# A change to a kernel

A Trainium2 kernel in Tile for eight cores. Each change is traced through the code before it is run; then its result is given, and at the end why.

## The inputs

From the reference program:

~~~python
kernel_name = 'mk_adaln_d1_jaxref_r8_cb75fe'
~~~

The reference program's inputs, by name, type and shape, before any split over the cores:

~~~text
L0_attn_hidden_states: bfloat16 [16, 256, 128]
L0_attn_in_proj_w: bfloat16 [128, 512]
L0_attn_conv_w: bfloat16 [256, 4]
L0_attn_conv_b: bfloat16 [256]
L0_attn_x_proj_w: bfloat16 [256, 96]
L0_attn_dt_proj_w: bfloat16 [64, 256]
L0_attn_dt_proj_b: bfloat16 [256]
L0_attn_dt_ln_w: bfloat16 [64]
L0_attn_b_ln_w: bfloat16 [16]
L0_attn_c_ln_w: bfloat16 [16]
L0_attn_A_log: bfloat16 [256, 16]
L0_attn_D_skip: bfloat16 [256]
L0_attn_out_proj_w: bfloat16 [256, 128]
L0_attn_input_ln_w: bfloat16 [128]
L0_attn_pre_moe_ln_w: bfloat16 [128]
L0_attn_gate_w: bfloat16 [128, 512]
L0_attn_up_w: bfloat16 [128, 512]
L0_attn_down_w: bfloat16 [512, 128]
L0_ffn_w1s: bfloat16 [128, 512]
L0_ffn_w2s: bfloat16 [128, 512]
L0_ffn_w3s: bfloat16 [512, 128]
L0_ffn_W1: bfloat16 [8, 128, 512]
L0_ffn_W2: bfloat16 [8, 128, 512]
L0_ffn_W3: bfloat16 [8, 512, 128]
L0_ffn_Wg: bfloat16 [128, 8]
L0_c: bfloat16 [16, 128]
L0_wmod: bfloat16 [128, 768]
~~~

## The kernel

This version passes the check below.

~~~python
import concourse.bass as bass
import concourse.tile as tile
from concourse import mybir
F32 = mybir.dt.float32
F32R = mybir.dt.float32r
F16 = mybir.dt.float16
BF16 = mybir.dt.bfloat16
AF = mybir.ActivationFunctionType
ALU = mybir.AluOpType
NB = 2
T = 256
P = 128
NS = 16
BIG = 1.0e36
LEAD = 6
def input_shard_spec():
    ax = ("core_a", "core_b", "hbm")
    return {
        "L0_attn_hidden_states": (ax, None, None),
        "L0_c": (ax, None),
    }
def kernel(tc, ins, outs):
    nc = tc.nc
    with tc.sbuf_pool(name="const", bufs=1) as cp, \
            tc.sbuf_pool(name="work", bufs=2) as wp, \
            tc.sbuf_pool(name="scan", bufs=3) as sp, \
            tc.psum_pool(name="pm", bufs=2) as pm, \
            tc.psum_pool(name="pd", bufs=2) as pd, \
            tc.psum_pool(name="pb", bufs=2) as pb, \
            tc.psum_pool(name="pacc", bufs=2) as pacc:
        body(tc, nc, ins, outs, cp, wp, sp, pm, pd, pb, pacc)
def body(tc, nc, ins, outs, cp, wp, sp, pm, pd, pb, pacc):
    V, S, G, PE, SY = nc.vector, nc.scalar, nc.gpsimd, nc.tensor, nc.sync
    A = lambda n: ins["L0_attn_" + n]
    Fi = lambda n: ins["L0_ffn_" + n]
    out = outs[0]
    LNEXP = "natural_log_exp_and_others"
    def ctile(shape, dt, name):
        return cp.tile(shape, dt, name=name)
    def mm(shape=None, dt=F32):
        return pm.tile(shape or [P, 512], dt, tag="mm", name="mm")
    col = lambda a: a.rearrange("(p o) -> p o", o=1)
    x_tok = wp.tile([P, NB, 2 * P], BF16, tag="x1", name="x_tok", bufs=1)
    stage = wp.tile([P, 4, 512], BF16, tag="act", name="stage", bufs=1)
    win, wg0, wu0 = stage[:, 0, :], stage[:, 1, :], stage[:, 2, :]
    wd0 = stage[:, 3, :].rearrange("p (c m) -> p c m", c=4)
    vecs = ctile([P, 8], BF16, "vecs")
    cT = ctile([P, NB], BF16, "cT")
    wmod = wp.tile([P, 768], BF16, tag="zt", name="wmod", bufs=1)
    cw = ctile([P, 2, 4], BF16, "cw")
    alog = ctile([P, 2, NS], BF16, "alog")
    xpw = ctile([P, 2, 96], BF16, "xpw")
    dtw0 = ctile([64, 256], BF16, "dtw0")
    brow0 = ctile([1, 256], BF16, "brow0")
    wout0 = ctile([P, 2, P], BF16, "wout0")
    wgate0 = ctile([P, 8], BF16, "wgate0")
    Wall = ctile([P, 9, 1536], BF16, "Wall")
    V.memset(vecs[:], 0.0)
    SY.dma_start(out=x_tok[:], in_=A("hidden_states")[:, :, :].rearrange("b (p j) h -> p b (j h)", j=2))
    S.dma_start(out=cT[:], in_=ins["L0_c"][:, :].rearrange("b d -> d b"))
    S.preload_act_table_set(LNEXP)
    SY.dma_start(out=wmod[:], in_=ins["L0_wmod"][:, :])
    SY.dma_start(out=win, in_=A("in_proj_w")[:, :])
    SY.dma_start(out=cw[:], in_=A("conv_w")[:, :].rearrange("(c p) k -> p c k", p=P))
    SY.dma_start(out=vecs[:, 0:1], in_=col(A("input_ln_w")[:]))
    SY.dma_start(out=alog[:], in_=A("A_log")[:, :].rearrange("(c p) n -> p c n", p=P))
    SY.dma_start(out=vecs[:, 5:7], in_=A("conv_b")[:].rearrange("(c p) -> p c", p=P))
    SY.dma_start(out=xpw[:], in_=A("x_proj_w")[:, :].rearrange("(c p) m -> p c m", p=P))
    SY.dma_start(out=vecs[0:64, 4:5], in_=col(A("dt_ln_w")[:]))
    SY.dma_start(out=vecs[64:80, 4:5], in_=col(A("b_ln_w")[:]))
    SY.dma_start(out=vecs[96:112, 4:5], in_=col(A("c_ln_w")[:]))
    SY.dma_start(out=dtw0[:], in_=A("dt_proj_w")[:, :])
    SY.dma_start(out=brow0[:, :], in_=A("dt_proj_b")[:].rearrange("(o f) -> o f", o=1))
    SY.dma_start(out=vecs[:, 2:4], in_=A("D_skip")[:].rearrange("(c p) -> p c", p=P))
    SY.dma_start(out=wout0[:], in_=A("out_proj_w")[:, :].rearrange("(c p) m -> p c m", p=P))
    SY.dma_start(out=vecs[:, 1:2], in_=col(A("pre_moe_ln_w")[:]))
    SY.dma_start(out=wg0, in_=A("gate_w")[:, :])
    SY.dma_start(out=wu0, in_=A("up_w")[:, :])
    SY.dma_start(out=wd0, in_=A("down_w")[:, :].rearrange("(c p) m -> p c m", p=P))
    SY.dma_start(out=wgate0[:], in_=Fi("Wg")[:, :])
    SY.dma_start(out=Wall[:, 8, 1024:1536].rearrange("p (c m) -> p c m", c=4), in_=Fi("w3s")[:, :].rearrange("(c p) m -> p c m", p=P))
    SY.dma_start(out=Wall[:, 8, 0:512], in_=Fi("w1s")[:, :])
    SY.dma_start(out=Wall[:, 8, 512:1024], in_=Fi("w2s")[:, :])
    SY.dma_start(out=Wall[:, 0:8, 0:512], in_=Fi("W1")[:, :, :].rearrange("e h i -> h e i"))
    SY.dma_start(out=Wall[:, 0:8, 512:1024], in_=Fi("W2")[:, :, :].rearrange("e h i -> h e i"))
    for e in range(8):
        SY.dma_start(out=Wall[:, e, 1024:1536].rearrange("p (c m) -> p c m", c=4),
                     in_=Fi("W3")[e, :, :].rearrange("(c p) m -> p c m", p=P))
    def diag(out_ap, in_ap, n):
        G.affine_select(out=out_ap, in_=in_ap, pattern=[[0, n], [-1, P]], compare_op=ALU.is_equal,
                        fill=0.0, base=0, channel_multiplier=1)
    def rsq(src, eps, name):
        l = wp.tile([P, T], F32, tag="rsl", name=name + "l")
        S.activation(out=l[:], in_=src, func=AF.Ln, bias=eps[:])
        r = wp.tile([P, T], F32, tag="rsr", name=name + "r")
        S.activation(out=r[:], in_=l[:], func=AF.Exp, scale=-0.5)
        return r
    recv = ctile([P, NB, 8, T], BF16, "recv")
    send = ctile([P, NB, T], BF16, "send")
    onesf = ctile([P, P], F32, "onesf")
    identb = ctile([P, P], BF16, "identb")
    cent32 = ctile([P, P], F32, "cent32")
    centb = ctile([P, P], BF16, "centb")
    epsln = ctile([P, 1], F32, "epsln")
    epsr = ctile([P, 1], F32, "epsr")
    meanr = ctile([P, P], F32R, "meanr")
    wmod32 = wp.tile([P, 768], F32, tag="PT", name="wmod32", bufs=2)
    identh = ctile([P, P], F16, "identh")
    onesr = ctile([P, T], F32R, "onesr")
    vec32 = ctile([P, 8], F32, "vec32")
    ncb = ctile([P, 2], F32, "ncb")
    lnw, premoe, catw = vec32[:, 0:1], vec32[:, 1:2], vec32[:, 4:5]
    mod = ctile([P, 6, NB], F32, "mod")
    Wk = ctile([P, 4, 256], F32R, "Wk")
    Wz = ctile([P, 256], F32R, "Wz")
    xw = ctile([P, 2, P], F32R, "xw")
    blk = ctile([P, P], F32R, "blk")
    dtw = ctile([P, 256], F32R, "dtw")
    brow = ctile([P, 256], F32R, "brow")
    aneg = ctile([P, 2, NS], F32, "aneg")
    dAs = [wp.tile([P, NS + 2, P], F32R, tag="dA%d" % c, name="dA", bufs=1) for c in range(2)]
    dD = ctile([P, 2, P], F32R, "dD")
    ones16 = ctile([P, P], F16, "ones16")
    sel = ctile([P, NS, P], F16, "sel")
    wout = ctile([P, 2, P], F32R, "wout")
    wg = ctile([P, 512], F32R, "wg")
    wu = ctile([P, 512], F32R, "wu")
    wd = ctile([P, 4, P], F32R, "wd")
    wgate = ctile([P, 8], F32, "wgate")
    identf = ctile([P, P], F32, "identf")
    tri = ctile([P, P], F16, "tri")
    iotaS = ctile([P, 768], F16, "iotaS")
    iota8 = ctile([P, 8], F32, "iota8")
    gbr = ctile([P, 2, P], F32, "gbr")
    it2 = ctile([P, 2, 8], F16, "it2")
    thr = ctile([P, 3], F32, "thr")
    ce = ctile([P, 8], F32, "ce")
    ones8 = ctile([P, 8], F32, "ones8")
    mhalf = ctile([P, 2], F32, "mhalf")
    sg = ctile([P, NB], F32, "sg")
    ec = ctile([P, NB], F32, "ec")
    sc = ctile([P, NB], F32, "sc")
    wgp = [ctile([P, 8], F32, "wgp%d" % b) for b in range(NB)]
    L0 = [ctile([P, 8], F32, "L0%d" % b) for b in range(NB)]
    hns = [ctile([P, T + 4], F32R, "hn%d" % b) for b in range(NB)]
    st = [dict() for _ in range(NB)]
    zeros = ctile([P, T], BF16, "zeros")
    keep = {}
    def warm(n):
        for _ in range(n):
            PE.matmul(keep["o"], lhsT=zeros[:, 0:P], rhs=zeros[:], start=keep["start"], stop=True, skip_group_check=True)
    def setup_first():
        V.memset(zeros[:], 0.0)
        keep.update(o=pacc.tile([P, T], F32, tag="yp", name="keep")[:], start=True)
        warm(8)
        G.memset(onesf[:], 1.0)
        G.affine_select(out=identb[:], in_=onesf[:], pattern=[[-1, P]], compare_op=ALU.is_equal, fill=0.0,
                        base=0, channel_multiplier=1)
        V.memset(epsln[:], 1e-5)
        V.memset(epsr[:], 1e-6)
        V.memset(meanr[:].bitcast(F32), 1.0 / P)
        V.memset(ones16[:], 1.0)
        for b in range(NB):
            V.memset(hns[b][:, 0:4].bitcast(F32), 0.0)
        V.tensor_scalar(out=cent32[:], in0=identb[:], scalar1=-1.0 / P, scalar2=None, op0=ALU.add)
        V.tensor_copy(out=centb[:], in_=cent32[:])
        G.tensor_copy(out=wmod32[:, 0:256], in_=wmod[:, 0:256])
        G.affine_select(out=sel[:], in_=ones16[:].unsqueeze(1).to_broadcast([P, NS, P]),
                        pattern=[[-1, NS], [0, P]], compare_op=ALU.is_equal, fill=0.0, base=-96,
                        channel_multiplier=1)
    def setup_mod():
        S.activation(out=ec[:], in_=cT[:], func=AF.Exp, scale=-1.0)
        S.activation(out=ec[:], in_=ec[:], func=AF.Ln, bias=1.0)
        S.activation(out=ec[:], in_=ec[:], func=AF.Exp, scale=-1.0)
        V.tensor_tensor(out=sc[:], in0=ec[:], in1=cT[:], op=ALU.mult)
    def mod_part(ks):
        pmod = mm([P, len(ks), NB])
        for i, k in enumerate(ks):
            PE.matmul(pmod[:, i, :], lhsT=wmod32[:, k * P:(k + 1) * P], rhs=sc[:], start=True, stop=True)
        yield
        for i, k in enumerate(ks):
            if k in (1, 4):
                V.tensor_scalar(out=mod[:, k, :], in0=pmod[:, i, :], scalar1=1.0, scalar2=None, op0=ALU.add)
            else:
                V.tensor_copy(out=mod[:, k, :], in_=pmod[:, i, :])
        yield
    def setup_wk():
        V.tensor_copy(out=vec32[:, 0:1], in_=vecs[:, 0:1])
        for h in range(2):
            if h:
                yield
            pw = pd.tile([P, 2, 256], F32, tag="pd", name="pw")
            for kk in range(2):
                for c in range(2):
                    PE.matmul(pw[:, kk, c * P:(c + 1) * P],
                              lhsT=cw[:, c, h * 2 + kk:h * 2 + kk + 1].to_broadcast([P, P]),
                              rhs=identb[:], start=True, stop=True)
            for kk in range(2):
                V.scalar_tensor_tensor(out=Wk[:, h * 2 + kk, :], in0=pw[:, kk, :], scalar=lnw, in1=win[:, 0:256],
                                       op0=ALU.mult, op1=ALU.mult)
        yield
        V.tensor_scalar(out=Wz[:], in0=win[:, 256:512], scalar1=lnw, scalar2=None, op0=ALU.mult)
    def setup_an():
        S.activation(out=aneg[:], in_=alog[:], func=AF.Exp)
        G.tensor_scalar(out=aneg[:], in0=aneg[:], scalar1=-1.0, scalar2=None, op0=ALU.mult)
        an2 = aneg[:].rearrange("p c n -> p (c n)")
        for i in range(0, 32, 8):
            diag(dAs[i // NS][:, i % NS:i % NS + 8, :], an2[:, i:i + 8].unsqueeze(2).to_broadcast([P, 8, P]), 8)
    def setup_b():
        V.memset(xw[:].bitcast(F32), 0.0)
        V.memset(dtw[:].bitcast(F32), 0.0)
        V.memset(brow[:].bitcast(F32), 0.0)
        V.memset(onesr[:].bitcast(F32), 1.0)
        V.memset(blk[:].bitcast(F32), 0.0)
        V.memset(blk[0:64, 0:64].bitcast(F32), 1.0 / 64)
        V.memset(blk[64:80, 64:80].bitcast(F32), 1.0 / 16)
        V.memset(blk[96:112, 96:112].bitcast(F32), 1.0 / 16)
        V.tensor_copy(out=vec32[:, 5:7], in_=vecs[:, 5:7])
        V.tensor_scalar(out=ncb[:], in0=vecs[:, 5:7], scalar1=-1.0, scalar2=None, op0=ALU.mult)
        V.tensor_copy(out=vec32[:, 4:5], in_=vecs[:, 4:5])
        V.tensor_copy(out=xw[:, :, 0:80], in_=xpw[:, :, 0:80])
        V.tensor_copy(out=xw[:, :, 96:112], in_=xpw[:, :, 80:96])
        V.tensor_copy(out=dtw[0:64, :], in_=dtw0[:])
        V.tensor_copy(out=brow[0:1, :], in_=brow0[:])
        V.tensor_copy(out=identh[:], in_=identb[:])
    def setup_late():
        V.tensor_copy(out=vec32[:, 1:4], in_=vecs[:, 1:4])
        diag(dD[:], vec32[:, 2:4].unsqueeze(2).to_broadcast([P, 2, P]), 2)
        V.tensor_copy(out=wout[:], in_=wout0[:])
        V.tensor_scalar(out=wg[:], in0=wg0, scalar1=premoe, scalar2=None, op0=ALU.mult)
        V.tensor_scalar(out=wu[:], in0=wu0, scalar1=premoe, scalar2=None, op0=ALU.mult)
        V.tensor_copy(out=wd[:], in_=wd0)
        V.tensor_copy(out=wgate[:], in_=wgate0[:])
        V.memset(ones8[:], 1.0)
        V.memset(mhalf[:], -0.5)
        yield
        yield from mod_part((2, 3, 4, 5))
        yield
        for k in (2, 5):
            V.tensor_scalar(out=sg[:], in0=mod[:, k, :], scalar1=0.0, scalar2=2.0, op0=ALU.is_ge, op1=ALU.mult)
            V.scalar_tensor_tensor(out=mod[:, k, :], in0=mod[:, k, :], scalar=-1.0, in1=mod[:, k, :], op0=ALU.mult, op1=ALU.max)
            V.tensor_scalar(out=mod[:, k, :], in0=mod[:, k, :], scalar1=0.25, scalar2=None, op0=ALU.max)
            V.scalar_tensor_tensor(out=mod[:, k, :], in0=sg[:], scalar=-1.0, in1=mod[:, k, :], op0=ALU.add, op1=ALU.mult)
        yield
        yield
        gws = []
        for b in range(NB):
            gw = wp.tile([P, 8], F32, tag="gw", name="gw")
            V.tensor_scalar(out=gw[:], in0=wgate[:], scalar1=mod[:, 4, b:b + 1], scalar2=None, op0=ALU.mult)
            gws.append(gw)
        yield
        pw = mm([P, 2, 2, 8])
        for b in range(NB):
            PE.matmul(pw[:, b, 0, :], lhsT=cent32[:], rhs=gws[b][:], start=True, stop=True)
            PE.matmul(pw[:, b, 1, :], lhsT=mod[:, 3, b:b + 1].to_broadcast([P, P]), rhs=wgate[:], start=True, stop=True)
        yield
        for b in range(NB):
            V.tensor_copy(out=wgp[b][:], in_=pw[:, b, 0, :])
            V.tensor_copy(out=L0[b][:], in_=pw[:, b, 1, :])
        yield
    def setup_pool():
        G.affine_select(out=identf[:], in_=onesf[:], pattern=[[-1, P]], compare_op=ALU.is_equal, fill=0.0,
                        base=0, channel_multiplier=1)
        G.affine_select(out=tri[:], in_=ones16[:], pattern=[[1, P]], compare_op=ALU.is_gt, fill=0.0,
                        base=0, channel_multiplier=-1)
        G.iota(iotaS[:, 0:512].rearrange("p (e r) -> p e r", e=8), pattern=[[256, 8], [1, 64]], base=0, channel_multiplier=0,
               allow_small_or_imprecise_dtypes=True)
        G.iota(iotaS[:, 512:768], pattern=[[1, 256]], base=512, channel_multiplier=0, allow_small_or_imprecise_dtypes=True)
        G.iota(it2[:], pattern=[[0, 2], [2, 8]], base=0, channel_multiplier=0, allow_small_or_imprecise_dtypes=True)
        G.iota(iota8[:], pattern=[[1, 8]], base=0, channel_multiplier=0, allow_small_or_imprecise_dtypes=True)
        G.iota(thr[:], pattern=[[64, 3]], base=64, channel_multiplier=0, allow_small_or_imprecise_dtypes=True)
        G.iota(ce[:], pattern=[[-64, 8]], base=448, channel_multiplier=0, allow_small_or_imprecise_dtypes=True)
    def pre_a(b):
        d = st[b]
        pt = mm([P, T])
        for j in range(2):
            PE.matmul(pt[:, j::2], lhsT=x_tok[:, b, j * P:(j + 1) * P], rhs=identb[:], start=True, stop=True)
        xT = ctile([P, T], BF16, "xT%d" % b)
        S.copy(out=xT[:], in_=pt[:])
        yield
        pxc = pb.tile([P, T], F32, tag="pb", name="pxc")
        PE.matmul(pxc[:], lhsT=centb[:], rhs=xT[:], start=True, stop=True)
        sq = wp.tile([P, T], F32R, tag="sq", name="sq")
        S.activation(out=sq[:], in_=pxc[:], func=AF.Square)
        yield
        pv = mm([P, T])
        PE.matmul(pv[:], lhsT=meanr[:], rhs=sq[:], start=True, stop=True)
        r = rsq(pv[:], epsln, "ln1")
        yield
        h0 = wp.tile([P, T], F32, tag="h0", name="h0")
        V.scalar_tensor_tensor(out=h0[:], in0=pxc[:], scalar=mod[:, 1, b:b + 1], in1=r[:], op0=ALU.mult, op1=ALU.mult)
        sq2 = wp.tile([P, T], F32R, tag="sq", name="sq2")
        S.activation(out=sq2[:], in_=h0[:], func=AF.Square, bias=mod[:, 0, b:b + 1])
        d["h0"] = h0
        yield
        pv2 = mm([P, T])
        PE.matmul(pv2[:], lhsT=meanr[:], rhs=sq2[:], start=True, stop=True)
        r2 = rsq(pv2[:], epsr, "rms1")
        yield
        hn = hns[b]
        V.scalar_tensor_tensor(out=hn[:, 4:T + 4], in0=h0[:], scalar=mod[:, 0, b:b + 1], in1=r2[:], op0=ALU.add, op1=ALU.mult)
        d.update(xT=xT, hn=hn)
        yield
    def make_hT(b):
        d = st[b]
        d["hT"] = ctile([P, T], F32, "hT%d" % b)
        G.tensor_scalar(out=d["hT"][:], in0=d["h0"][:], scalar1=mod[:, 0, b:b + 1], scalar2=None, op0=ALU.add)
    def in_proj(b):
        d = st[b]
        pxs = mm([P, 2, T]) if b else pd.tile([P, 2, T], F32, tag="pd", name="pxs")
        for c in range(2):
            for k in range(4):
                PE.matmul(pxs[:, c, :], lhsT=Wk[:, k, c * P:(c + 1) * P], rhs=d["hn"][:, k + 1:k + 1 + T],
                          start=(k == 0), stop=(k == 3))
        d["pxs"] = pxs
    def x_silu(b):
        d = st[b]
        xs = ctile([P, 2, T], F32R, "xs%d" % b)
        for c in range(2):
            S.activation(out=xs[:, c, :], in_=d["pxs"][:, c, :], func=AF.Silu, bias=vec32[:, 5 + c:6 + c])
        d["xs"] = xs
    def z_proj(b):
        pz = mm([P, 2, T]) if b else pd.tile([P, 2, T], F32, tag="pd", name="pz")
        for c in range(2):
            PE.matmul(pz[:, c, :], lhsT=Wz[:, c * P:(c + 1) * P], rhs=st[b]["hn"][:, 4:T + 4], start=True, stop=True)
        st[b]["pz"] = pz
    def z_silu(b):
        zs = ctile([P, 2, T], F32, "zs%d" % b)
        S.activation(out=zs[:], in_=st[b]["pz"][:], func=AF.Silu)
        st[b]["zs"] = zs
    def sigm(t):
        S.activation(out=t, in_=t, func=AF.Ln, bias=1.0)
        S.activation(out=t, in_=t, func=AF.Exp, scale=-1.0)
    def pre_b1():
        d = st[1]
        in_proj(1)
        xs = ctile([P, 2, T], F32R, "xs1")
        e = wp.tile([P, 2, T], F32, tag="sgg", name="ex")
        for c in range(2):
            S.activation(out=e[:, c, :], in_=d["pxs"][:, c, :], func=AF.Exp, scale=-1.0, bias=ncb[:, c:c + 1])
        yield
        yield
        sigm(e[:])
        yield
        yield
        yield
        for c in range(2):
            V.scalar_tensor_tensor(out=xs[:, c, :], in0=d["pxs"][:, c, :], scalar=vec32[:, 5 + c:6 + c], in1=e[:, c, :],
                                   op0=ALU.add, op1=ALU.mult)
        d["xs"] = xs
        yield
        x_proj(1)
        yield
        yield
    def pre_z1():
        d = st[1]
        z_proj(1)
        e = wp.tile([P, 2, T], F32, tag="sgg", name="ez")
        S.activation(out=e[:], in_=d["pz"][:], func=AF.Exp, scale=-1.0)
        yield
        yield
        sigm(e[:])
        yield
        yield
        yield
        zs = ctile([P, 2, T], F32, "zs1")
        V.tensor_tensor(out=zs[:], in0=d["pz"][:], in1=e[:], op=ALU.mult)
        d["zs"] = zs
        yield
    def x_proj(b):
        d = st[b]
        pp = pacc.tile([P, T], F32, tag="yp", name="pp")
        for c in range(2):
            PE.matmul(pp[:], lhsT=xw[:, c, :], rhs=d["xs"][:, c, :], start=(c == 0), stop=(c == 1))
        sq3 = wp.tile([P, T], F32R, tag="sq", name="sq3")
        S.activation(out=sq3[:], in_=pp[:], func=AF.Square)
        d.update(pp=pp, sq3=sq3)
    def pre_c(b):
        d = st[b]
        pv3 = mm([P, T])
        PE.matmul(pv3[:], lhsT=blk[:], rhs=d["sq3"][:], start=True, stop=True)
        r3 = rsq(pv3[:], epsr, "rms2")
        yield
        if b:
            yield
            yield
        pn = wp.tile([P, T], F32R, tag="pn", name="pn", bufs=1)
        V.scalar_tensor_tensor(out=pn[:], in0=d["pp"][:], scalar=catw, in1=r3[:], op0=ALU.mult, op1=ALU.mult)
        pnh = ctile([P, T], F16, "pnh%d" % b)
        V.tensor_copy(out=pnh[:], in_=pn[:])
        d["pnh"] = pnh
        dt = ctile([P, 2, T], F32R, "dt%d" % b)
        uT = ctile([P, 2, 2, P], F16, "uT%d" % b)
        d.update(dt=dt, uT=uT, dB={}, a={}, Cb={}, pn=pn)
        yield
    def pre_dt(b, cs):
        d = st[b]
        while "pn" not in d:
            yield
            yield
        pn, pnh, dt, uT = d["pn"], d["pnh"], d["dt"], d["uT"]
        for c in cs:
            pdt = mm([P, T])
            PE.matmul(pdt[:], lhsT=dtw[:, c * P:(c + 1) * P], rhs=pn[:], start=True, stop=False)
            PE.matmul(pdt[:], lhsT=brow[:, c * P:(c + 1) * P], rhs=onesr[:], start=False, stop=True)
            if c == 0:
                pbt = pm.tile([P, 2, P], F16, tag="mm", name="pbt")
                for j in range(2):
                    PE.transpose(pbt[:, j, :], pnh[:, j * P:(j + 1) * P], identh[:])
            sgd = wp.tile([P, T], F32, tag="sgd", name="sgd")
            S.activation(out=sgd[:], in_=pdt[:], func=AF.Abs)
            S.activation(out=sgd[:], in_=sgd[:], func=AF.Exp, scale=-1.0)
            S.activation(out=sgd[:], in_=sgd[:], func=AF.Ln, bias=1.0)
            yield
            if c == 0:
                BT = wp.tile([P, 2, NS], F16, tag="BT", name="BT")
                V.tensor_copy(out=BT[:], in_=pbt[:, :, 64:80])
                d["BT"] = BT
            yield
            yield
            u = wp.tile([P, T], F16, tag="u", name="u")
            V.scalar_tensor_tensor(out=dt[:, c, :], in0=pdt[:], scalar=0.0, in1=sgd[:], op0=ALU.max, op1=ALU.add)
            V.tensor_tensor(out=u[:], in0=dt[:, c, :], in1=d["xs"][:, c, :], op=ALU.mult)
            V.memset(dt[:, c, 0:1].bitcast(F32), BIG)
            yield
            put = pm.tile([P, 2, P], F16, tag="mm", name="put")
            for j in range(2):
                PE.transpose(put[:, j, :], u[:, j * P:(j + 1) * P], identh[:])
            S.copy(out=uT[:, :, c, :], in_=put[:])
            d["ready"] = c
            yield
            yield
    def build_dB(b, i):
        d = st[b]
        q, j = divmod(i, 2)
        t = sp.tile([P, 4, P], F16, tag="dB", bufs=12, name="dB")
        col = d["BT"][:, j, q * 4:(q + 1) * 4].unsqueeze(2).to_broadcast([P, 4, P])
        diag(t[:], col, 4)
        d["dB"][q, j] = t
    def front(b, u):
        d = st[b]
        c, q = divmod(u, 8)
        pa = pd.tile([P, 2, T], F32, tag="pd", name="pa")
        for i in range(2):
            PE.matmul(pa[:, i, :], lhsT=dAs[c][:, q * 2 + i, :], rhs=d["dt"][:, c, :], start=True, stop=True)
        a = sp.tile([P, 2 * T], F32, tag="a", bufs=LEAD + 2, name="a")
        S.activation(out=a[:], in_=pa[:].rearrange("p n t -> p (n t)"), func=AF.Exp)
        d["a"][u] = a
        if c == 0:
            pc = pd.tile([P, 2, T], F32, tag="pd", name="pc")
            for i in range(2):
                PE.matmul(pc[:, i, :], lhsT=sel[:, q * 2 + i, :], rhs=d["pnh"][:], start=True, stop=True)
            Cb = sp.tile([P, 2, T], F16, tag="Cb", bufs=9, name="Cb")
            S.copy(out=Cb[:], in_=pc[:])
            d["Cb"][q] = Cb
    def drive(b, u):
        d = st[b]
        c, q = divmod(u, 8)
        pbb = pb.tile([P, 2, T], F32, tag="pb", name="pbb")
        for j in range(2):
            PE.matmul(pbb[:, :, j * P:(j + 1) * P], lhsT=d["uT"][:, j, c, :],
                      rhs=d["dB"][q // 2, j][:, (q % 2) * 2:(q % 2) * 2 + 2, :], start=True, stop=True)
        d["pbb", u] = pbb
    def scan(b, u):
        d = st[b]
        q = u % 8
        hs = sp.tile([P, 2 * T], F16, tag="hs", bufs=4, name="hs")
        V.tensor_tensor_scan(out=hs[:], data0=d["a"][u][:], data1=d["pbb", u][:].rearrange("p n t -> p (n t)"), initial=0.0,
                             op0=ALU.mult, op1=ALU.add)
        hc = sp.tile([P, 2, T], F16, tag="hc", bufs=3, name="hc")
        eng = V if (u == 15 and b == 1) or (b == 0 and u % 4 == 3) else G
        eng.tensor_tensor(out=hc[:], in0=hs[:].rearrange("p (n t) -> p n t", n=2), in1=d["Cb"][q][:], op=ALU.mult)
        d["hc", u] = hc
    def collect(b, u):
        d = st[b]
        c, q = divmod(u, 8)
        if u == 0:
            d["yp"] = pacc.tile([P, 2, T], F32, tag="yp", name="yp")
            d["y2"] = ctile([P, 2, T], F32R, "y2%d" % b)
        yp, hc = d["yp"], d["hc", u]
        if q == 0:
            PE.matmul(yp[:, c, :], lhsT=dD[:, c, :], rhs=d["xs"][:, c, :], start=True, stop=False, skip_group_check=True)
        for i in range(2):
            PE.matmul(yp[:, c, :], lhsT=identh[:], rhs=hc[:, i, :], start=False, stop=(q == 7 and i == 1), skip_group_check=True)
    def gate(b, c):
        d = st[b]
        V.tensor_tensor(out=d["y2"][:, c, :], in0=d["yp"][:, c, :], in1=d["zs"][:, c, :], op=ALU.mult)
    def ff(b):
        d = st[b]
        fh = d["yp"][:, 0, :]
        ft = d["yp"][:, 1, :].rearrange("p (j h) -> p j h", j=2)
        d["fh"] = fh
        def acc(o, l, r, start=False, stop=False):
            PE.matmul(o, lhsT=l, rhs=r, start=start, stop=stop, skip_group_check=True)
        fpool, ftag = (pb, "pb") if b else (pm, "mm")
        def bank(shape):
            return fpool.tile(shape, F32, tag=ftag, name="fbank")
        def hot(n):
            if b:
                warm(n)
        acc(fh, identf[:], d["hT"][:])
        yield
        y2 = d["y2"]
        for c in range(2):
            acc(fh, wout[:, c, :], y2[:, c, :])
        sq = wp.tile([P, T], F32R, tag="sq", name="sq")
        S.activation(out=sq[:], in_=fh, func=AF.Square)
        hot(2)
        yield
        yield
        pv = bank([P, T])
        PE.matmul(pv[:], lhsT=meanr[:], rhs=sq[:], start=True, stop=True)
        r = rsq(pv[:], epsr, "rms3")
        hot(5)
        yield
        hn = wp.tile([P, T], F32R, tag="hn2", name="hn2", bufs=1)
        V.tensor_tensor(out=hn[:], in0=fh, in1=r[:], op=ALU.mult)
        act = wp.tile([P, 4, T], F32R, tag="act", name="act", bufs=1)
        yield
        def ffn(w):
            res = []
            for q in range(2):
                pg = mm([P, 2, T]) if b and w is wu and q == 0 else bank([P, 2, T])
                for i in range(2):
                    k = q * 2 + i
                    PE.matmul(pg[:, i, :], lhsT=w[:, k * P:(k + 1) * P], rhs=hn[:], start=True, stop=True)
                res.append(pg)
            return res
        S.preload_act_table_set("silu_and_others")
        pgs = ffn(wg)
        sgs = []
        for q in range(2):
            sgg = wp.tile([P, 2, T], F32, tag="sgg", name="sgg")
            S.activation(out=sgg[:], in_=pgs[q][:], func=AF.Silu)
            sgs.append(sgg)
        S.preload_act_table_set("gelu_and_others" if b else LNEXP)
        hot(2)
        yield
        yield
        pus = ffn(wu)
        yield
        for q in range(2):
            V.tensor_tensor(out=act[:, q * 2:q * 2 + 2, :], in0=pus[q][:], in1=sgs[q][:], op=ALU.mult)
        yield
        for k in range(4):
            acc(fh, wd[:, k, :], act[:, k, :])
        yield
        x1 = wp.tile([P, T], F32, tag="x1", name="x1", bufs=1)
        V.scalar_tensor_tensor(out=x1[:], in0=fh, scalar=mod[:, 2, b:b + 1], in1=d["xT"][:], op0=ALU.mult, op1=ALU.add)
        yield
        pl = bank([P, 2, 8])
        for j in range(2):
            acc(ft[:, j, :], x1[:, j::2], identf[:], start=(j == 0))
        for j in range(2):
            PE.matmul(pl[:, j, :], lhsT=x1[:, j::2], rhs=wgp[b][:], start=True, stop=True)
        yield
        bs = wp.tile([P, 2, 6], F32, tag="bs", name="bs")
        ba = wp.tile([P, 2, 2], F32, tag="ba", name="ba")
        for j in range(2):
            V.bn_stats(out=bs[:, j, :], in_=ft[:, j, :])
        for j in range(2):
            V.bn_aggr(out=ba[:, j, :], in_=bs[:, j, :])
        ve = wp.tile([P, 2], F32, tag="ve", name="ve")
        V.tensor_scalar(out=ve[:], in0=ba[:, :, 1], scalar1=1e-5, scalar2=None, op0=ALU.add)
        r2 = wp.tile([P, 2], F32, tag="r2", name="r2")
        G.tensor_tensor(out=r2[:], in0=ve[:], in1=mhalf[:], op=ALU.pow)
        yield
        yield
        lg = wp.tile([P, 2, 8], F32, tag="lg", name="lg")
        mx = wp.tile([P, 2, 8], F32, tag="mx", name="mx")
        ix = wp.tile([P, 2, 8], mybir.dt.uint32, tag="ix", name="ix")
        xh = wp.tile([P, 2, P], F16, tag="xh", name="xh")
        for j in range(2):
            V.scalar_tensor_tensor(out=lg[:, j, :], in0=pl[:, j, :], scalar=r2[:, j:j + 1], in1=L0[b][:],
                                   op0=ALU.mult, op1=ALU.add)
        for j in range(2):
            V.max(out=mx[:, j, :], in_=lg[:, j, :])
        for j in range(2):
            V.max_index(out=ix[:, j, :], in_max=mx[:, j, :], in_values=lg[:, j, :])
        oh = wp.tile([P, 2, 8], F16, tag="oh", name="oh")
        V.tensor_tensor(out=oh[:], in0=iota8[:].unsqueeze(1).to_broadcast([P, 2, 8]), in1=ix[:, :, 0:1].to_broadcast([P, 2, 8]),
                        op=ALU.is_equal)
        for j in range(2):
            V.tensor_scalar(out=xh[:, j, :], in0=ft[:, j, :], scalar1=ba[:, j, 0:1], scalar2=r2[:, j:j + 1],
                            op0=ALU.subtract, op1=ALU.mult)
        ixf = wp.tile([P, 2, 1], F32, tag="ixf", name="ixf")
        V.tensor_copy(out=ixf[:], in_=ix[:, :, 0:1])
        d.update(xh=xh, acc=acc, ft=ft)
        yield
        pr = bank([P, 3, 8])
        acc(pr[:, 0:2, :], ones16[:], it2[:], start=True)
        acc(pr[:, 0:2, :], tri[:], oh[:])
        acc(pr[:, 1, :], ones16[:], oh[:, 0, :], stop=True)
        acc(pr[:, 2, :], ones16[:], oh[:, 0, :], start=True)
        acc(pr[:, 2, :], ones16[:], oh[:, 1, :], stop=True)
        yield
        t1 = wp.tile([P, 2, 8], F32, tag="t1", name="t1")
        ph = wp.tile([P, 2, 1], F32, tag="ph", name="ph")
        Pm = wp.tile([P, 2, 768], F16, tag="Pm", name="Pm")
        for j in range(2):
            V.scalar_tensor_tensor(out=t1[:, j, :], in0=pr[:, j, :], scalar=1.0, in1=oh[:, j, :], op0=ALU.mult, op1=ALU.mult,
                                   accum_out=ph[:, j, :])
        gtt = wp.tile([P, 8, 3], F32, tag="gtt", name="gtt")
        V.tensor_tensor(out=gtt[:], in0=pr[:, 2, :].unsqueeze(2).to_broadcast([P, 8, 3]),
                        in1=thr[:].unsqueeze(1).to_broadcast([P, 8, 3]), op=ALU.is_gt)
        for j in range(2):
            V.tensor_scalar(out=Pm[:, j, 0:512], in0=iotaS[:, 0:512], scalar1=ph[:, j, :], scalar2=None, op0=ALU.is_equal)
        d.update(Pm=Pm)
        yield
        nbk = wp.tile([P, 8, 1], F32, tag="nbk", name="nbk")
        V.tensor_reduce(out=nbk[:], in_=gtt[:], axis=mybir.AxisListType.X, op=ALU.add)
        nb2 = nbk[:].rearrange("p e o -> p (e o)")
        rk = wp.tile([P, 2, 1], F32, tag="rk", name="rk")
        V.scalar_tensor_tensor(out=rk[:], in0=ixf[:], scalar=-256.0, in1=ph[:], op0=ALU.mult, op1=ALU.add)
        t3 = wp.tile([P, 2, 1], F32, tag="t3", name="t3")
        V.scalar_tensor_tensor(out=t3[:], in0=ixf[:], scalar=-192.0, in1=ph[:], op0=ALU.mult, op1=ALU.add)
        inc = wp.tile([P, 8], F32, tag="inc", name="inc")
        V.tensor_tensor_scan(out=inc[:], data0=ones8[:], data1=nb2, initial=0.0, op0=ALU.mult, op1=ALU.add)
        dl = wp.tile([P, 8], F32, tag="dl", name="dl")
        V.tensor_tensor(out=dl[:], in0=inc[:], in1=nb2, op=ALU.subtract)
        le = wp.tile([P, 3, 8], F32, tag="le", name="le")
        V.tensor_tensor(out=le[:], in0=inc[:].unsqueeze(1).to_broadcast([P, 3, 8]),
                        in1=iota8[:, 0:3].unsqueeze(2).to_broadcast([P, 3, 8]), op=ALU.is_le)
        yield
        V.scalar_tensor_tensor(out=dl[:], in0=dl[:], scalar=64.0, in1=ce[:], op0=ALU.mult, op1=ALU.add)
        ef = wp.tile([P, 3], F32, tag="ef", name="ef")
        V.tensor_reduce(out=ef[:].unsqueeze(2), in_=le[:], axis=mybir.AxisListType.X, op=ALU.add)
        t2 = wp.tile([P, 2, 8], F32, tag="t2", name="t2")
        V.tensor_tensor(out=t2[:], in0=oh[:], in1=dl[:].unsqueeze(1).to_broadcast([P, 2, 8]), op=ALU.mult)
        ei = wp.tile([P, 3], mybir.dt.int32, tag="ei", name="ei")
        V.tensor_scalar(out=ei[:], in0=ef[:], scalar1=7.0, scalar2=None, op0=ALU.min)
        dd = wp.tile([P, 2, 1], F32, tag="dd", name="dd")
        V.tensor_reduce(out=dd[:], in_=t2[:], axis=mybir.AxisListType.X, op=ALU.add)
        V.scalar_tensor_tensor(out=dd[:], in0=rk[:], scalar=64.0, in1=dd[:], op0=ALU.is_ge, op1=ALU.mult)
        pos = wp.tile([P, 2, 1], F32, tag="pos", name="pos")
        V.tensor_tensor(out=pos[:], in0=t3[:], in1=dd[:], op=ALU.add)
        for j in range(2):
            V.tensor_scalar(out=Pm[:, j, 512:768], in0=iotaS[:, 512:768], scalar1=pos[:, j, :], scalar2=None, op0=ALU.is_equal)
        d.update(Po=1, ei=ei)
        yield
    def moe_shared(b):
        d = st[b]
        acc, ft, xh = d["acc"], d["ft"], d["xh"]
        g2, sb, gb = mod[:, 4, b:b + 1], mod[:, 3, b:b + 1], mod[:, 5, b:b + 1]
        spool, stag = (pb, "pb") if b else (pd, "pd")
        def sbank(shape):
            return spool.tile(shape, F32, tag=stag, name="sbank")
        pxt = sbank([P, T])
        for j in range(2):
            PE.matmul(pxt[:, j * P:(j + 1) * P], lhsT=xh[:, j, :], rhs=identh[:], start=True, stop=True)
        h2 = wp.tile([P, T], F16, tag="h2", name="h2", bufs=1)
        S.activation(out=h2[:], in_=pxt[:], func=AF.Identity, scale=g2, bias=sb)
        if b == 0:
            pgb = sbank([P, 2, P])
            for i in range(2):
                PE.matmul(pgb[:, i, :], lhsT=mod[:, 5, i:i + 1].to_broadcast([P, P]), rhs=identf[:], start=True, stop=True)
            S.activation(out=gbr[:], in_=pgb[:], func=AF.Copy)
        yield
        yield
        gs = wp.tile([P, 4, T], BF16, tag="gs", name="gs", bufs=1)
        for q in range(2):
            p1 = sbank([P, 2, T])
            for i in range(2):
                k = (q * 2 + i) * P
                PE.matmul(p1[:, i, :], lhsT=Wall[:, 8, k:k + P], rhs=h2[:], start=True, stop=True)
            ge = wp.tile([P, 2, T], F16, tag="ge", name="ge")
            S.activation(out=ge[:], in_=p1[:], func=AF.Gelu)
            p2 = sbank([P, 2, T])
            for i in range(2):
                k = 512 + (q * 2 + i) * P
                PE.matmul(p2[:, i, :], lhsT=Wall[:, 8, k:k + P], rhs=h2[:], start=True, stop=True)
            yield
            V.tensor_tensor(out=gs[:, q * 2:q * 2 + 2, :], in0=p2[:], in1=ge[:], op=ALU.mult)
            yield
        pzs = sbank([P, T])
        for k in range(4):
            PE.matmul(pzs[:], lhsT=Wall[:, 8, 1024 + k * P:1024 + (k + 1) * P], rhs=gs[:, k, :], start=(k == 0), stop=(k == 3))
        zsT = wp.tile([P, T], F16, tag="zsT", name="zsT", bufs=1)
        S.activation(out=zsT[:], in_=pzs[:], func=AF.Copy, scale=gb)
        yield
        yield
        for j in range(2):
            acc(ft[:, j, :], zsT[:, j * P:(j + 1) * P], identh[:])
        yield
        yield
    def moe_permute(b):
        d = st[b]
        while "Pm" not in d:
            yield
            yield
        xh, Pm = d["xh"], d["Pm"]
        g2, sb = mod[:, 4, b:b + 1], mod[:, 3, b:b + 1]
        xs = wp.tile([P, 704], F16, tag="xsl", name="xsl", bufs=2)
        d["xs2"] = xs
        def part(lo, hi):
            ps = pb.tile([P, hi - lo], F32, tag="pb", name="ps") if b else mm([P, hi - lo])
            for j in range(2):
                PE.matmul(ps[:], lhsT=xh[:, j, :], rhs=Pm[:, j, lo:hi], start=(j == 0), stop=(j == 1))
            S.activation(out=xs[:, lo:hi], in_=ps[:], func=AF.Identity, scale=g2, bias=sb)
        for h in range(2):
            part(h * 256, h * 256 + 256)
        yield
        yield
        while "Po" not in d:
            yield
            yield
        _, eid = nc.values_load_multi_w_load_instructions(
            d["ei"][0:1, :], engines=[mybir.EngineType.SP], min_val=0, max_val=7,
            skip_runtime_bounds_check_because="the count of experts is clamped to 7 when it is written")
        d["Wo"] = wp.tile([P, 3, 1536], BF16, tag="dA%d" % b, name="Wo", bufs=1)
        for i in range(3):
            SY.dma_start(out=d["Wo"][:, i:i + 1, :], in_=Wall[:, bass.ds(eid[i], 1), :])
        part(512, 704)
        yield
        yield
    def moe_experts(b):
        d = st[b]
        acc, ft, Pm, xs = d["acc"], d["ft"], d["Pm"], d["xs2"]
        PT = wp.tile([P, 6, T], F16, tag="PT", name="PT", bufs=2)
        z = wp.tile([P, 6, P], F16, tag="z", name="z", bufs=2)
        gus, pks, ges, ups = {}, {}, {}, {}
        NE = 11
        def wsl(e, W, k):
            o = W * 512 + k * P
            return Wall[:, e, o:o + P] if e < 8 else d["Wo"][:, e - 8, o:o + P]
        def copy(o, i):
            if "aside" in keep:
                S.activation(out=o, in_=i, func=AF.Copy)
            else:
                V.tensor_copy(out=o, in_=i)
        def zbank():
            if "zp" not in keep:
                keep["zp"] = mm([P, 2, 2, P])
            return keep["zp"][:, b, :, :]
        def third(e):
            h = e % 2 * 64
            for k in range(4):
                PE.matmul(zbank()[h:h + 64, e // 2 % 2, :], lhsT=gus[e][:, k, :], rhs=wsl(e, 2, k), start=(k == 0), stop=(k == 3),
                          skip_group_check=True)
        def gate_out(e):
            s0 = e // 4 * 2
            gbb = gbr[:, b, :].unsqueeze(1)
            if e == 10:
                V.tensor_tensor(out=z[:, 4, :], in0=zbank()[:, 0, :], in1=gbr[:, b, :], op=ALU.mult)
                V.tensor_tensor(out=z[0:64, 5, :], in0=zbank()[0:64, 1, :], in1=gbr[0:64, b, :], op=ALU.mult)
            else:
                V.tensor_tensor(out=z[:, s0:s0 + 2, :], in0=zbank(), in1=gbb.to_broadcast([P, 2, P]), op=ALU.mult)
        def back(e):
            for s in ((4, 5) if e == 10 else (e // 4 * 2, e // 4 * 2 + 1)):
                n = 64 if s == 5 else P
                for j in range(2):
                    acc(ft[:, j, :], PT[0:n, s, j * P:(j + 1) * P], z[0:n, s, :], stop=(s == 5 and j == 1))
        def finish(e):
            gus[e] = wp.tile([P, 4, 64], F16, tag="gu", name="gu", bufs=4)
            if e in ups:
                G.tensor_tensor(out=gus[e][:], in0=ups[e][:], in1=ges[e][:], op=ALU.mult)
            else:
                V.tensor_tensor(out=gus[e][:], in0=pks[e][:, 1, :, :], in1=ges[e][:], op=ALU.mult)
        ppt = None
        for e in range(NE):
            xe = xs[:, e * 64:(e + 1) * 64]
            pool, tag = (pb, "pb") if b and ("live" in keep or e % 4 >= 2) else (pd, "pd")
            pk = pool.tile([P, 2, 4, 64], F32, tag=tag, name="pk")
            for m in range(2):
                for k in range(4):
                    PE.matmul(pk[:, m, k, :], lhsT=wsl(e, m, k), rhs=xe, start=True, stop=True)
            ge = wp.tile([P, 4, 64], F16, tag="ge2", name="ge2", bufs=4)
            S.activation(out=ge[:], in_=pk[:, 0, :, :], func=AF.Gelu)
            pks[e], ges[e] = pk, ge
            if "aside" in keep:
                ups[e] = wp.tile([P, 4, 64], F16, tag="up", name="up", bufs=3)
                S.activation(out=ups[e][:], in_=pk[:, 1, :, :], func=AF.Copy)
            if e >= 2:
                third(e - 2)
            if e in (2, 6):
                h = e // 4
                ppt = mm([P, 3, T], F16)
                for s in range(3):
                    for j in range(2):
                        PE.transpose(ppt[:, s, j * P:(j + 1) * P], Pm[:, j, (h * 3 + s) * P:(h * 3 + s + 1) * P], identh[:])
            if e == 7:
                back(3)
            yield
            if e >= 1:
                finish(e - 1)
            if e in (5, 9):
                gate_out(e - 2)
            if e in (2, 6):
                copy(PT[:, h * 3:h * 3 + 3, :], ppt[:])
            yield
        third(9)
        yield
        finish(10)
        yield
        back(7)
        third(10)
        yield
        gate_out(10)
        yield
        back(10)
        yield
        V.tensor_copy(out=send[:, b, :], in_=ft.rearrange("p j h -> p (j h)"))
        yield
    def chain(*gens):
        for g in gens:
            yield from g
    def take(g, n=1):
        for _ in range(n):
            keep["odd", id(g)] = not keep.get(("odd", id(g)), False)
            if next(g, 0) == 0:
                return False
        return True
    with tc.manual_schedule(engines={mybir.EngineType.Activation, mybir.EngineType.PE, mybir.EngineType.DVE, mybir.EngineType.Pool}):
        setup_first()
        p0, p1, wk, late = pre_a(0), pre_a(1), setup_wk(), setup_late()
        take(p0)
        take(p1)
        warm(1)
        take(p0)
        take(p1)
        setup_mod()
        warm(1)
        take(p0)
        warm(2)
        for _ in mod_part((0, 1)):
            pass
        take(p1)
        setup_an()
        take(p0)
        take(p1)
        take(wk)
        warm(2)
        take(p0)
        take(wk)
        take(p1)
        S.preload_act_table_set("silu_and_others")
        warm(3)
        take(p0)
        in_proj(0)
        take(wk)
        take(p1)
        G.tensor_copy(out=wmod32[:, 256:768], in_=wmod[:, 256:768])
        make_hT(0)
        make_hT(1)
        setup_pool()
        setup_b()
        x_silu(0)
        z_proj(0)
        warm(2)
        z_silu(0)
        x_proj(0)
        S.preload_act_table_set(LNEXP)
        take(late)
        c0 = chain(pre_c(0), pre_dt(0, (0,)))
        take(c0)
        take(late)
        take(c0)
        warm(1)
        take(late)
        take(c0, 2)
        for i in range(8):
            build_dB(0, i)
        take(c0, 2)
        take(c0)
        front(0, 0)
        drive(0, 0)
        take(c0)
        front(0, 1)
        nf, nb = 2, 0
        first = chain(pre_b1(), pre_c(1), pre_dt(1, (0,)))
        others = chain(pre_dt(0, (1,)), pre_z1(), pre_dt(1, (1,)), late)
        ff0 = ff(0)
        m0 = None
        def can_front():
            return nf < min(32, g + LEAD + 1) and st[nf // 16].get("ready", -1) >= nf % 16 // 8
        def fill():
            nonlocal m0
            if g < 16:
                if g >= 1:
                    take(first)
                take(others)
                return
            if g == 16:
                for _ in first:
                    pass
                for _ in others:
                    pass
                return
            take(ff0)
            if nf == 32 and "xh" in st[0]:
                if m0 is None:
                    S.preload_act_table_set("gelu_and_others")
                    m0 = chain(moe_shared(0), moe_permute(0), moe_experts(0))
                take(m0)
        for g in range(32):
            if g + 1 < 32:
                drive(*divmod(g + 1, 16))
            early = nf - g < 4
            if early and can_front():
                front(*divmod(nf, 16))
                nf += 1
            if not early:
                fill()
                if can_front():
                    front(*divmod(nf, 16))
                    nf += 1
            if g >= 2 and g != 17:
                collect(*divmod(g - 2, 16))
            if g == 16:
                collect(0, 15)
            if g in (11, 27):
                if g == 27:
                    f1 = ff(1)
                take(f1 if g == 27 else ff0)
            if early:
                fill()
            scan(*divmod(g, 16))
            if g in (9, 25):
                gate(g // 16, 0)
            if g == 16:
                gate(0, 1)
            while "BT" in st[1] and nb < min(8, (g - 8) * 2):
                build_dB(1, nb)
                nb += 1
            fill()
            if nf % 16 >= 8 and can_front():
                front(*divmod(nf, 16))
                nf += 1
        collect(1, 14)
        collect(1, 15)
        gate(1, 1)
        keep.update(o=st[0]["fh"], start=False)
        for _ in ff0:
            pass
        S.preload_act_table_set(LNEXP)
        if m0 is None:
            m0 = chain(moe_shared(0), moe_permute(0), moe_experts(0))
        if keep.get(("odd", id(m0))):
            take(m0)
        keep["aside"] = True
        take(f1, 8)
        take(m0, 2)
        take(f1, 2)
        take(m0, 2)
        take(f1, 2)
        take(m0, 2)
        take(f1, 2)
        s1, p1, e1 = moe_shared(1), moe_permute(1), moe_experts(1)
        take(f1)
        take(s1, 2)
        take(m0, 2)
        take(f1)
        take(p1, 2)
        take(s1)
        while take(f1):
            pass
        del keep["aside"]
        take(s1)
        keep["live"] = True
        def pair():
            if "live" in keep and not take(m0, 2):
                del keep["live"]
        pair()
        take(e1, 2)
        pair()
        while take(p1, 2):
            pass
        while take(e1, 2):
            pair()
            take(s1)
        while take(s1):
            pass
    with tc.collective(replica_groups=[list(range(8))], shared_outs=[recv[:]], sems=2) as cc:
        for b in range(NB):
            cc.remote_dma_broadcast_einops(recv[:, b, :, :], send[:, b, :], remote_sem=cc.sems[b], repeat="R p f -> S p R f")
        for b in range(NB):
            cc.wait_inc(cc.sems[b], 16, acquire=[recv[:, b, :, :]])
            SY.dma_start(out=out[:, :, :].rearrange("(r b) (p j) h -> b p r (j h)", b=NB, j=2)[b], in_=recv[:, b, :, :])
~~~

## The check

Each version is built for the chip and then run in the instruction-level simulator with its race detector on. The run must end, and the outputs must be finite and agree with the reference within bounds. A version can fail by a data race, a semaphore race, a deadlock, NaN or inf, wrong values, a read of memory that it has not written, or a refusal by the build. The simulator fills memory that was never written with NaN and refuses most reads of bytes that still belong to an earlier tile. Tile gives a tile its slot at its first write; tiles of one tag take their slots in the order in which the code first writes them, while other ready work may be reordered; a deadlock over slots is found when the kernel is built. The race detector takes semaphore waits and drains, with what follows from them, as order. Queue order serves between TensorE's matmuls and transposes, except in the row-tile case below; on another engine it does not order a compute instruction's write after an earlier compute instruction's read, whatever the distance. It also counts as data races, when nothing orders them, two engines on one PSUM bank and 32-partition quadrant, reads included; two matmuls from different row tiles of one tiling mode into one bank and quadrant; and two Pool instructions in which different Q7 cores both read or both write the same 16 partitions, the cores being counted from each operand's start partition. A wait on an engine's compute instruction covers its earlier compute instructions. Most reads of SBUF or PSUM bytes last written under another tensor's name are refused, padding included.

## Change 1, to the kernel above

~~~diff
--- before.py
+++ after.py
@@ -131,7 +131,7 @@
     tri = ctile([P, P], F16, "tri")
     iotaS = ctile([P, 768], F16, "iotaS")
     iota8 = ctile([P, 8], F32, "iota8")
-    gbr = ctile([P, 2, P], F32, "gbr")
+    gbr = ctile([P, P], F32, "gbr")
     it2 = ctile([P, 2, 8], F16, "it2")
     thr = ctile([P, 3], F32, "thr")
     ce = ctile([P, 8], F32, "ce")
@@ -651,9 +651,8 @@
         h2 = wp.tile([P, T], F16, tag="h2", name="h2", bufs=1)
         S.activation(out=h2[:], in_=pxt[:], func=AF.Identity, scale=g2, bias=sb)
         if b == 0:
-            pgb = sbank([P, 2, P])
-            for i in range(2):
-                PE.matmul(pgb[:, i, :], lhsT=mod[:, 5, i:i + 1].to_broadcast([P, P]), rhs=identf[:], start=True, stop=True)
+            pgb = sbank([P, P])
+            PE.matmul(pgb[:], lhsT=mod[:, 5, 1:2].to_broadcast([P, P]), rhs=identf[:], start=True, stop=True)
             S.activation(out=gbr[:], in_=pgb[:], func=AF.Copy)
         yield
         yield
@@ -730,28 +729,48 @@
                 V.tensor_copy(out=o, in_=i)
         def zbank():
             if "zp" not in keep:
-                keep["zp"] = mm([P, 2, 2, P])
-            return keep["zp"][:, b, :, :]
+                keep["zp"] = mm([P, 2, 256])
+            return keep["zp"][:, b, :]
+        def swapped(e):
+            return b == 1 and e >= 8
         def third(e):
-            h = e % 2 * 64
+            if swapped(e):
+                h, o = e % 2 * 64, e // 2 % 2 * P
+                for k in range(4):
+                    PE.matmul(zbank()[h:h + 64, o:o + P], lhsT=gus[e][:, k, :], rhs=wsl(e, 2, k), start=(k == 0), stop=(k == 3),
+                              skip_group_check=True)
+                return
+            o = e % 4 * 64
             for k in range(4):
-                PE.matmul(zbank()[h:h + 64, e // 2 % 2, :], lhsT=gus[e][:, k, :], rhs=wsl(e, 2, k), start=(k == 0), stop=(k == 3),
+                PE.matmul(zbank()[:, o:o + 64], lhsT=wsl(e, 2, k), rhs=gus[e][:, k, :], start=(k == 0), stop=(k == 3),
                           skip_group_check=True)
+            if e in (3, 7, 10):
+                n = e % 4 * 64 + 64
+                d["zt"] = sp.tile([P, 2 * T], F16, tag="hs", bufs=4, name="zt")
+                S.activation(out=d["zt"][:, 0:n], in_=zbank()[:, 0:n], func=AF.Copy, scale=mod[:, 5, b:b + 1])
+        def slots(e):
+            return [(s, min(P, 704 - s * P)) for s in range(e // 4 * 2, e // 4 * 2 + 2)]
+        def flip(e):
+            if not swapped(e):
+                d["pz"] = mm([P, 2, P], F16)
+                for s, n in slots(e):
+                    PE.transpose(d["pz"][0:n, s % 2, :], d["zt"][:, s % 2 * P:s % 2 * P + n], identh[:])
         def gate_out(e):
-            s0 = e // 4 * 2
-            gbb = gbr[:, b, :].unsqueeze(1)
-            if e == 10:
-                V.tensor_tensor(out=z[:, 4, :], in0=zbank()[:, 0, :], in1=gbr[:, b, :], op=ALU.mult)
-                V.tensor_tensor(out=z[0:64, 5, :], in0=zbank()[0:64, 1, :], in1=gbr[0:64, b, :], op=ALU.mult)
-            else:
-                V.tensor_tensor(out=z[:, s0:s0 + 2, :], in0=zbank(), in1=gbb.to_broadcast([P, 2, P]), op=ALU.mult)
+            if e != 10:
+                s0 = e // 4 * 2
+                copy(z[:, s0:s0 + 2, :], d["pz"][:])
+                return
+            for s, n in slots(e):
+                if swapped(e):
+                    V.tensor_tensor(out=z[0:n, s, :], in0=zbank()[0:n, s % 2 * P:s % 2 * P + P], in1=gbr[0:n, :], op=ALU.mult)
+                else:
+                    V.tensor_copy(out=z[0:n, s, :], in_=d["pz"][0:n, s % 2, :])
         def back(e):
-            for s in ((4, 5) if e == 10 else (e // 4 * 2, e // 4 * 2 + 1)):
-                n = 64 if s == 5 else P
+            for s, n in slots(e):
                 for j in range(2):
                     acc(ft[:, j, :], PT[0:n, s, j * P:(j + 1) * P], z[0:n, s, :], stop=(s == 5 and j == 1))
         def finish(e):
-            gus[e] = wp.tile([P, 4, 64], F16, tag="gu", name="gu", bufs=4)
+            gus[e] = wp.tile([P, 4, 64], F16, tag="gu", name="gu", bufs=5)
             if e in ups:
                 G.tensor_tensor(out=gus[e][:], in0=ups[e][:], in1=ges[e][:], op=ALU.mult)
             else:
@@ -768,25 +787,30 @@
             S.activation(out=ge[:], in_=pk[:, 0, :, :], func=AF.Gelu)
             pks[e], ges[e] = pk, ge
             if "aside" in keep:
-                ups[e] = wp.tile([P, 4, 64], F16, tag="up", name="up", bufs=3)
+                ups[e] = sp.tile([P, 4, 64], F16, tag="Cb", name="up", bufs=9)
                 S.activation(out=ups[e][:], in_=pk[:, 1, :, :], func=AF.Copy)
             if e >= 2:
                 third(e - 2)
-            if e in (2, 6):
-                h = e // 4
-                ppt = mm([P, 3, T], F16)
+            if e in (2, 5):
+                h = e // 5
+                ppt = pb.tile([P, 3, T], F16, tag="pb", name="ppt") if b == 0 and h == 0 else mm([P, 3, T], F16)
                 for s in range(3):
                     for j in range(2):
                         PE.transpose(ppt[:, s, j * P:(j + 1) * P], Pm[:, j, (h * 3 + s) * P:(h * 3 + s + 1) * P], identh[:])
+            if e in (6, 10):
+                flip(e - 3)
             if e == 7:
                 back(3)
             yield
             if e >= 1:
                 finish(e - 1)
-            if e in (5, 9):
-                gate_out(e - 2)
-            if e in (2, 6):
-                copy(PT[:, h * 3:h * 3 + 3, :], ppt[:])
+            if e in (6, 10):
+                gate_out(e - 3)
+            if e in (2, 5):
+                if h == 0:
+                    V.tensor_copy(out=PT[:, 0:3, :], in_=ppt[:])
+                else:
+                    copy(PT[:, 3:6, :], ppt[:])
             yield
         third(9)
         yield
@@ -794,6 +818,9 @@
         yield
         back(7)
         third(10)
+        yield
+        yield
+        flip(10)
         yield
         gate_out(10)
         yield
@@ -938,11 +965,15 @@
         if keep.get(("odd", id(m0))):
             take(m0)
         keep["aside"] = True
-        take(f1, 8)
-        take(m0, 2)
+        take(f1, 7)
+        take(m0, 3)
+        take(f1)
+        take(m0)
         take(f1, 2)
         take(m0, 2)
-        take(f1, 2)
+        take(f1)
+        take(m0, 2)
+        take(f1)
         take(m0, 2)
         take(f1, 2)
         s1, p1, e1 = moe_shared(1), moe_permute(1), moe_experts(1)
@@ -951,18 +982,17 @@
         take(m0, 2)
         take(f1)
         take(p1, 2)
-        take(s1)
+        take(m0, 2)
         while take(f1):
             pass
         del keep["aside"]
-        take(s1)
+        take(s1, 2)
         keep["live"] = True
         def pair():
             if "live" in keep and not take(m0, 2):
                 del keep["live"]
         pair()
         take(e1, 2)
-        pair()
         while take(p1, 2):
             pass
         while take(e1, 2):
~~~

### Trace

1. The hunks in order.
- `gbr` shrinks from [P,2,P] to [P,P] F32.
- `moe_shared(0)` fills it with one matmul from `mod[:, 5, 1:2]`; `pgb` (tag "pd") is [P,P].
- `zbank` becomes [P,2,256] F32, still 2 KiB, tag "mm".
- `third` has two forms. The usual form swaps the operands and writes all 128 partitions by 64 columns, then ScalarE writes `zt` (pool `sp`, tag "hs"). The old form stays for b=1, e>=8.
- `flip` transposes `zt` into a new "mm" tile `pz`. `gate_out` copies it into `z`, and `back` uses `slots`.
- "gu" goes from 4 to 5 bufs; `up` moves to tag "Cb" (9).
- `ppt` is built at e=2 and e=5, the first for b=0 in "pb". `flip` runs at e=6 and 10, and two yields plus `flip(10)` enter the tail.
- The final takes are reordered and one `pair()` goes.

2. Is `gbr` right with one row? The matmul gives out[m,n] = sum over k of mod[k,5,1]·identf[k,n] = mod[n,5,1], the gate of b=1 on every partition. Its only reader is `gate_out` under `swapped(e)`, which needs b == 1. Closed.

3. Shapes of `third`. `lhsT=wsl(e, 2, k)` is [128 i, 128 m] and `rhs=gus[e][:, k, :]` is [128 i, 64], so the output [128,64] is the transposed z, in columns 0, 64, 128, 192 for e%4 = 0..3. BF16 weights against an F16 moving operand already occur in `p1` of `moe_shared`. After e=3 and 7, n=256; after e=10, n=192. The gate now lies along partitions, so `scale=mod[:, 5, b:b + 1]` is the correct [P,1] operand.

4. Could a `start` clear an open group? The Trainium skill says `first_mm` clears bits, not data, over the bank and the written quadrants. Each `third` issues its four matmuls together on PE, where the schedule is manual, so no other group in this bank is open between k=0 and k=3. Finished columns keep their data.

5. Slot arithmetic. `slots(3)` = (0,128),(1,128); `slots(7)` = (2,128),(3,128); `slots(10)` = (4,128),(5,64). `flip(10)` for b=0 reads `zt` columns 0:128 and 128:192, all within the 192 written, into `pz[0:128,0]` and `pz[0:64,1]`; `gate_out` copies exactly those. Transposes of even, aligned 128-element F16 runs meet the skill's pairing rule for 2-byte output. For b=1, e=8 and 9 fill partitions 0:64 and 64:128 of columns 0:128, and e=10 fills partitions 0:64 of columns 128:256; the reads match.

6. Where does each generator stand after the main loop? `nf` equals g+7 from g=10 on, so it reaches 32 at g=25, between that trip's two fills. `m0` gets one take at g=25 and two in each of 26..31: 13. Shared plus permute yield 10+4 = 14 times, so the odd flag is set and one extra take brings `m0` to the end of permute. `f1` is at its first yield.

7. New take order, with expert halves as a/b.
- `f1` runs to yield 8, which writes `pus`: q=0 in "mm", q=1 in "pb".
- `m0` runs 0a, 0b, 1a, touching only "pd".
- `f1` yield 9 reads `pus`; `m0` 1b; `f1` 10, 11.
- `m0` 2a, 2b; `f1` 12; `m0` 3; `f1` 13; `m0` 4; `f1` 14, 15, 16.
- `s1` two takes; `m0` 5; `f1` 17; `p1` two; `m0` 6; the rest of `f1`.
- `aside` ends; `s1` two; `m0` 7; `e1` 0; `p1` ends.
- Loop trip i: `e1` i, then `m0` 7+i through trip 3, then `m0`'s tail.

8. Does "mm" (two slots) lock up? `zp` first appears at `m0` 2a and holds one slot to the end. The other slot serves these pairs:
- `ppt` 5a, read 5b.
- `pz` 6a, read 6b.
- `e1` `ppt` 2a/2b.
- `m0` `pz` 10a/10b.
- `e1` `ppt` 5a/5b.
- `e1` `pz` 6a/6b.
- `m0` tail `flip(10)`/`gate_out(10)`.
- `e1` `pz` 10a/10b.

The tail has yields after `third(9)`, `finish(10)`, `third(10)`, the blank one, and `flip(10)`, so trip 6 takes the flip and the gate together. Every pair falls inside one two-step take, and `pus` q=0 is read at yield 9, before 2a. No pair overlaps another.

9. "pb" (two slots). `ppt` of b=0 is written 2a and read 2b by `V.tensor_copy`; `pl` comes only at `f1` 12. Then `pl`, `pr` with `pxt`, and `ps` follow, each pair fitting. In the loop, trip 1 leaves `pk` of e1=1 and `p2` of q=1 live, and trip 2 writes `pk` of e1=2 before the last read of either in code. Could that cycle? `finish(1)` on VectorE needs only the older `pk` and its `ge`, and the VectorE work ahead of it does not need the new `pk`. So it runs while PE waits and frees a slot. `pzs` in trip 3 finds one slot free.

10. `pk` of b=0 stays in "pd" while b=1 stays in "pb" under "live". `m0`'s longer tail ends at trip 7 and "live" drops in trip 8, with `e1` still at expert 8. `e1` 9 then takes "pd" and 10 takes "pb"; each has room.

11. Reused SBUF tags. `up` is 512 B in a 1024 B "Cb" slot; `Cb`'s readers are the `hc` multiplies, all issued before the first `up`. `zt` has the shape of `hs`; five are made over four slots, and the first is finished at `flip(3)` long before the fifth. "gu" at 5 covers at most a few pending tiles per stream, each read by the next `third`. Space shrinks: -1536 for `up`, -512 for `gbr`, +512 for "gu".

12. Is data ready for each read? `zt` of 3 is made at e=5a and flipped at 6a; that of 7 at 9a, flipped at 10a. `third(8)` at 10a overwrites columns 0:64 only after ScalarE's read from 9a, a dependence Tile records. `z` 0,1 is ready at 6b before `back(3)` at 7a; `z` 2,3 at 10b before `back(7)` in the tail. `PT` 3..5 comes at e=5 from `Pm` 384:768, whose upper part is written by `f1` yield 19; `e1` reaches 5 well after. `xs` 512:704 and `Wo` come from `p1`, which ends before trip 1.

13. Bank conflicts: ScalarE reads `zp` while PE writes the other half for the other b. It is one tile, and Tile serializes two engines on one bank of a tensor. `h` at the copies is set in the same trip (0 at e=2, 1 at e=5), and `third`'s `h` is local.

14. Finding: no fault stands. The riskiest access is `pz` sharing the one free "mm" slot with `ppt` across two interleaved streams; it closes because `flip` and `gate_out` always fall in one two-step take, as `while take(e1, 2)` and `pair()` force. The forecast is that the version passes.

Verdict before the run: it passes the check (chance of passing: 86 in 100).

### Result

The version passed the check.

## Why change 1 passed

A near version deadlocked:

~~~text
concourse.bass_interp.DeadlockException: Deadlock detected!
Tile mm_1548 (needed by I-1549, InstMatmult from kernel.py::757) is waiting for a slot of tag 'mm' (without tag= or offset=, a tile's tag is its name) of pool 'pm' (bufs=2); all of that tag's slots are held by mm_1390, mm_1541.
If the tiles on a line above must be live at the same time, raise bufs= for their tag or give some of them another tag.
Core 0, ins I-1550, InstMatmult from kernel.py::757 deadlocked waiting for instruction I-1549, InstMatmult from kernel.py::757 to start in instruction I-1550
[cut]
~~~

From that version to this one:

~~~diff
--- before.py
+++ after.py
@@ -792,6 +792,6 @@
             if e >= 2:
                 third(e - 2)
-            if e in (2, 6):
-                h = e // 4
+            if e in (2, 5):
+                h = e // 5
                 ppt = pb.tile([P, 3, T], F16, tag="pb", name="ppt") if b == 0 and h == 0 else mm([P, 3, T], F16)
                 for s in range(3):
@@ -807,5 +807,5 @@
             if e in (6, 10):
                 gate_out(e - 3)
-            if e in (2, 6):
+            if e in (2, 5):
                 if h == 0:
                     V.tensor_copy(out=PT[:, 0:3, :], in_=ppt[:])
~~~

The tight place is tag "mm", with two slots. `keep["zp"] = mm([P, 2, 256])` takes one and keeps it, since both batches go on writing it. One slot is left for the second `ppt` (for batch 1, both) and for the new `pz` of `flip`.

What keeps it right is `if e in (2, 5):`. The second `ppt` is transposed in expert 5's first half and copied into `PT` in its second half, so its slot is free before `flip(e - 3)` writes `pz` at expert 6.

The near version had `if e in (2, 6):`. There expert 6's first half wrote `ppt` and then `pz`, while `ppt`'s reader, `copy(PT[:, 3:6, :], ppt[:])`, stands in the second half, behind `gate_out(e - 3)`, which reads `pz`. With the engines' order fixed by `tc.manual_schedule`, the copy waits behind `gate_out`, `gate_out` for `pz`, and `pz` for the copy.

The message says that mm_1548 waits while mm_1390 and mm_1541 hold both slots. Line 757, counted from the hunk headers, is the `PE.transpose` of `flip`, so mm_1548 is `pz`. The six numbers between 1541 and 1548 match the six transposes of `ppt`, and mm_1390 is then `zp`, the one tile of the tag that is held for long. The rule is the message's: tiles live together need that many slots. Tile found the cycle in the build, so nothing of the near version reached a chip.

The trace in hindsight. The forecast was right. Step 8 decided it: it gives `zp` one slot to the end and lists `ppt` 5a/5b and `pz` 6a/6b as separate pairs, which is where the near version differs. Its pairs recount correctly.

Step 14 is false in part: flip and gate_out fall in one take "as `while take(e1, 2)` and `pair()` force". Expert 6 of batch 0 is driven by a plain `take(m0, 2)`, not by `pair()`. Nor is that the reason that the slot closes: the near version also had `flip` and `gate_out` of expert 6 in one two-step take, and it deadlocked. What closes it is that `ppt` is read before `pz` is written, as step 8 lists. Step 14 also puts the risk "across two interleaved streams"; the near run shows that one stream suffices when both tiles fall in the same expert.

The pass settles for this check the slot questions of steps 8 to 11 and the bank question of step 13; it settles nothing about a chip.

To carry over. When a change adds a tile to a PSUM tag of which one slot is held for long, list write and last read of every other tile of that tag half-step by half-step, and check that no earlier tile's reader is queued behind the new tile's reader.
